# A change to a kernel

A Trainium2 kernel in Tile for eight cores. Each change is traced through the code before it is run; then its result is given, and at the end why.

## The inputs

From the reference program:

~~~python
kernel_name = 'mk_sandwich_d1_jaxref_r8_9905da'
_drawn_inputs = setup_float32
def setup_float32(seed: int=0):
    np.random.seed(seed)
    _w = jnp.asarray
    def _L0_attn_setup():
        import jax, jax.numpy as jnp
        import numpy as np
        B, N, D = (8, 256, 128)
        key = jax.random.key(0)
        k1, k2, k3, k4 = jax.random.split(key, 4)
        data = jax.random.normal(k1, (B, N, D), dtype=jnp.float32)
        W1 = jax.random.normal(k2, (1, D), dtype=jnp.float32) * 0.02
        b1 = jnp.zeros((D,), dtype=jnp.float32)
        W2 = jax.random.normal(k3, (2 * D, D), dtype=jnp.float32) * 0.02
        return {'data': data, 'W1': W1, 'b1': b1, 'W2': W2}
    _L0_attn_in = _L0_attn_setup()
    def _L0_ffn_setup():
        import jax, jax.numpy as jnp
        import numpy as np
        D_IN, D_HID = (128, 512)
        def _ternary(key, shape):
            return jax.random.randint(key, shape, -1, 2).astype(jnp.float32)
        def _tlin(x, w, s):
            return jnp.einsum('bsi,oi->bso', x, w) * s
        key = jax.random.key(0)
        ks = jax.random.split(key, 12)
        inv = lambda fan: 1.0 / np.sqrt(fan).astype(np.float32)
        return {'x': jax.random.normal(ks[0], (4, 256, D_IN), dtype=jnp.float32), 'w1_w': _ternary(ks[1], (D_HID, D_IN)), 'w1_s': jax.random.uniform(ks[2], (D_HID,), dtype=jnp.float32) * inv(D_IN), 'w2_w': _ternary(ks[3], (D_HID, D_IN)), 'w2_s': jax.random.uniform(ks[4], (D_HID,), dtype=jnp.float32) * inv(D_IN), 'h1_w': _ternary(ks[5], (D_HID, D_HID)), 'h1_s': jax.random.uniform(ks[6], (D_HID,), dtype=jnp.float32) * inv(D_HID), 'h2_w': _ternary(ks[7], (D_HID, D_HID)), 'h2_s': jax.random.uniform(ks[8], (D_HID,), dtype=jnp.float32) * inv(D_HID), 'w3_w': _ternary(ks[9], (D_IN, D_HID)), 'w3_s': jax.random.uniform(ks[10], (D_IN,), dtype=jnp.float32) * inv(D_HID)}
    _L0_ffn_in = _L0_ffn_setup()
    _d = {'L0_attn_data': _L0_attn_in['data'], 'L0_attn_W1': _L0_attn_in['W1'], 'L0_attn_b1': _L0_attn_in['b1'], 'L0_attn_W2': _L0_attn_in['W2'], 'L0_ffn_w1_w': _L0_ffn_in['w1_w'], 'L0_ffn_w1_s': _L0_ffn_in['w1_s'], 'L0_ffn_w2_w': _L0_ffn_in['w2_w'], 'L0_ffn_w2_s': _L0_ffn_in['w2_s'], 'L0_ffn_h1_w': _L0_ffn_in['h1_w'], 'L0_ffn_h1_s': _L0_ffn_in['h1_s'], 'L0_ffn_h2_w': _L0_ffn_in['h2_w'], 'L0_ffn_h2_s': _L0_ffn_in['h2_s'], 'L0_ffn_w3_w': _L0_ffn_in['w3_w'], 'L0_ffn_w3_s': _L0_ffn_in['w3_s']}
    _x0 = _d['L0_attn_data']
    _d['L0_attn_data'] = jax.random.normal(jax.random.fold_in(jax.random.key(0), 1), (2, 1024, 128), dtype=_x0.dtype)
    del _x0
    return _d
def setup_float32(seed=0):
    import zlib
    import numpy as np
    out = dict(_drawn_inputs(seed))
    spreads = {'L0_attn_b1': (0.0, 0.269)}
    factors = {}
    for name, (base, spread) in spreads.items():
        noise = np.random.default_rng([zlib.crc32(name.encode()), seed]).standard_normal(out[name].shape)
        drawn = base * np.exp(spread * noise) if base else spread * noise
        out[name] = jnp.asarray(drawn.astype(out[name].dtype))
    for name, factor in factors.items():
        out[name] = (out[name] * factor).astype(out[name].dtype)
    return out
def setup_inputs():
    return {k: jnp.asarray(v).astype(jnp.bfloat16) for k, v in setup_float32(0).items()}
~~~

## The kernel

This version passes the check below.

~~~python
import concourse.bass as bass
from concourse import mybir
from concourse.libnrt import PhysicalAddress, get_dma_mask_from_physical, logical_to_physical_core_id
BF = mybir.dt.bfloat16
F32 = mybir.dt.float32
ACT = mybir.ActivationFunctionType
OP = mybir.AluOpType
ET = mybir.EngineType
LNEXP = "natural_log_exp_and_others"
def input_shard_spec():
    ax = ("core_a", "core_b", "hbm")
    spec = {"L0_attn_data": ("core_a", None, None)}
    for n in ("w1", "w2", "h1", "h2", "w3"):
        if n[0] == "h":
            spec["L0_ffn_%s_w" % n] = (("core_a", "core_b"), "hbm")
            spec["L0_ffn_%s_s" % n] = (("core_a", "core_b"),)
        else:
            spec["L0_ffn_%s_w" % n] = (ax, None)
            spec["L0_ffn_%s_s" % n] = (ax,)
    return spec
def kernel(tc, ins, outs):
    nc = tc.nc
    out = outs[0]
    data = ins["L0_attn_data"]
    with (
        tc.sbuf_pool(name="sb", bufs=1) as sb,
        tc.psum_pool(name="pt", bufs=2) as pt,
        tc.psum_pool(name="pm", bufs=6) as pm,
        tc.manual_schedule(engines={ET.PE, ET.Activation, ET.DVE, ET.Pool, ET.SP}),
    ):
        def T(shape, dt, name):
            return sb.tile(shape, dt, name=name)
        every = T([128, 2, 4, 2, 128], BF, "every")
        wall0 = T([128, 2, 8, 64], BF, "wall0")
        wall1 = T([128, 8, 256], BF, "wall1")
        wall2 = T([128, 8, 320], BF, "wall2")
        xa = T([128, 4, 2, 128], BF, "xa")
        sraw = T([64, 2], BF, "sraw")
        srah = T([128, 2], BF, "srah")
        s3 = T([16, 1], BF, "s3")
        w1rep = T([128, 128], BF, "w1rep")
        W2 = T([128, 2, 128], BF, "W2")
        b1b = T([128, 1], BF, "b1b")
        nat = {}
        for n, p, i in (("w1", 64, 128), ("w2", 64, 128), ("h1", 128, 256), ("h2", 128, 256), ("w3", 16, 512)):
            nat[n] = T([p, i], BF, "nat_" + n)
        col = lambda n: ins[n].rearrange("(p j) -> p j", j=1)
        rows = data[0].rearrange("(q p u) d -> p q u d", q=4, u=2)
        nc.sync.dma_start(out=xa[:, 0:2], in_=rows[:, 0:2])
        nc.scalar.dma_start(out=xa[:, 2:4], in_=rows[:, 2:4])
        nc.scalar.preload_act_table_set(LNEXP)
        nc.scalar.dma_start(out=sraw[:, 0:1], in_=col("L0_ffn_w1_s"))
        nc.scalar.dma_start(out=sraw[:, 1:2], in_=col("L0_ffn_w2_s"))
        nc.sync.dma_start(out=srah[:, 0:1], in_=col("L0_ffn_h1_s"))
        nc.sync.dma_start(out=w1rep[:], in_=ins["L0_attn_W1"][0:1, :].broadcast_to([128, 128]))
        nc.sync.dma_start(out=W2[:], in_=ins["L0_attn_W2"].rearrange("(h d) e -> d h e", h=2))
        nc.sync.dma_start(out=b1b[:], in_=col("L0_attn_b1"))
        ident = T([128, 128], BF, "ident")
        nc.gpsimd.memset(ident[:], 1.0)
        nc.gpsimd.affine_select(
            out=ident[:], in_=ident[:], pattern=[[-1, 128]], compare_op=OP.is_equal,
            fill=0.0, base=0, channel_multiplier=1,
        )
        for n in ("w1", "w2", "h1"):
            nc.gpsimd.dma_start(out=nat[n][:], in_=ins["L0_ffn_%s_w" % n][:, :])
        nc.gpsimd.dma_start(out=srah[:, 1:2], in_=col("L0_ffn_h2_s"))
        nc.gpsimd.dma_start(out=nat["h2"][:], in_=ins["L0_ffn_h2_w"][:, :])
        warm = T([128, 128], BF, "warm")
        nc.vector.memset(warm[:], 0.0)
        eps = T([128, 1], F32, "eps")
        nc.vector.memset(eps[:], 1e-5)
        onef = T([128, 1], F32, "onef")
        nc.vector.memset(onef[:], 1.0)
        nhalf = T([128, 2], F32, "nhalf")
        nc.vector.memset(nhalf[:], -0.5)
        ones = T([128, 128], BF, "ones")
        nc.vector.memset(ones[:], 1.0)
        nc.vector.memset(every[:], 0.0)
        pid = nc.vector.partition_id()
        g = pid % 4
        cen = T([128, 128], BF, "cen")
        nc.vector.tensor_scalar(cen[:], ident[:], 1.0 / 128, None, OP.subtract)
        pw = pm.tile([128, 512], F32, name="pm")
        def dummy(n):
            for _ in range(n):
                nc.tensor.matmul(pw[:, :128], warm[:], warm[:], start=True, stop=True)
        def dummy_on(src, n):
            for _ in range(n):
                nc.tensor.matmul(pw[:, :128], warm[:], src, start=True, stop=True)
        gp = nc.tensor.partition_id() % 4
        dummy(10)
        pw1 = pt.tile([128, 384], F32, name="pt")
        pw2 = pt.tile([128, 320], F32, name="pt")
        def wmm():
            for i, n in ((0, "w1"), (1, "w2")):
                nc.tensor.matmul(pw1[:, i * 64 : i * 64 + 64], nat[n][:], diag[:, i, :], start=True, stop=True)
            for b in range(2):
                nc.tensor.matmul(pw1[:, 128 + b * 128 : 256 + b * 128], nat["h1"][:, b * 128 : b * 128 + 128], diagh[:, 0, :], start=True, stop=True)
        def wmm2():
            for b in range(2):
                nc.tensor.matmul(pw2[:, b * 128 : b * 128 + 128], nat["h2"][:, b * 128 : b * 128 + 128], diagh[:, 1, :], start=True, stop=True)
            for ji in range(4):
                nc.tensor.matmul(pw2[:, 256 + ji * 16 : 272 + ji * 16], nat["w3"][:, ji * 128 : ji * 128 + 128], diag3[:], start=True, stop=True)
        def aggr(mv, s6):
            for t in range(mv.shape[1]):
                nc.vector.bn_aggr(out=mv[:, t, :], in_=s6[:, t, :])
        st = T([128, 8, 6], F32, "st")
        def bn(m):
            nc.vector.bn_stats(out=st[:, m, :], in_=xa[:, m // 2, m % 2, :])
        xo = T([128, 2, 128], BF, "xo")
        po = pm.tile([128, 2, 128], BF, name="pm")
        px = [pm.tile([128, 4, 128], BF, name="pm") for _ in range(2)]
        def tx(m):
            nc.tensor.transpose(px[m // 4][:, m % 4, :], xa[:, m // 2, m % 2, :], ident[:])
        perm = lambda a: a.rearrange("d u (p t) -> d t u p", t=2)
        flat = lambda a: a.rearrange("d t n -> d (t n)")
        spl = lambda a: a.rearrange("d t (u p) -> d t u p", u=2)
        for m in range(4):
            tx(m)
        xT = T([128, 8, 128], BF, "xT")
        bn(0)
        bn(1)
        nc.vector.tensor_copy(xo[:], xa[:, bass.ds(g, 1), :, :].rearrange("p q u d -> p (q u) d"))
        xp = T([128, 2, 128], BF, "xp")
        for u, eng in ((0, nc.sync), (1, nc.gpsimd)):
            for t in range(2):
                eng.dma_start(out=xp[u * 64 : u * 64 + 64, t, :], in_=xo[bass.ds(t, 64, step=2), u, :])
        nc.sync.dma_start(out=s3[:], in_=col("L0_ffn_w3_s"))
        nc.sync.dma_start(out=nat["w3"][:], in_=ins["L0_ffn_w3_w"][:, :])
        diagh = T([128, 2, 128], BF, "diagh")
        def mkdiagh(i):
            nc.gpsimd.tensor_tensor(diagh[:, i, :], ident[:], srah[:, i : i + 1].to_broadcast([128, 128]), OP.mult)
        mkdiagh(0)
        diag = T([64, 2, 64], BF, "diag")
        nc.gpsimd.tensor_tensor(
            diag[:], ident[0:64, None, 0:64].to_broadcast([64, 2, 64]),
            sraw[:, :, None].to_broadcast([64, 2, 64]), OP.mult,
        )
        mkdiagh(1)
        b1 = T([128, 1], F32, "b1")
        nc.gpsimd.tensor_copy(b1[:], b1b[:])
        tb = T([128, 1], F32, "tb")
        nc.gpsimd.tensor_scalar(tb[:], b1[:], -1.0, 20.0, OP.mult, OP.add)
        for m in range(2, 7):
            bn(m)
        for u in range(2):
            nc.tensor.transpose(po[:, u, :], xa[:, bass.ds(gp, 1), u, :].rearrange("p q d -> p (q d)"), ident[:])
        for m in range(4, 8):
            tx(m)
        xoT = T([128, 2, 128], BF, "xoT")
        nc.scalar.copy(spl(xoT[:]), perm(po[:]))
        nc.scalar.copy(xT[:, 0:4, :], px[0][:])
        pc = pm.tile([128, 256], F32, name="pm")
        nc.tensor.matmul(pc[:], cen[:], flat(xoT[:]), start=True, stop=True)
        nc.scalar.copy(xT[:, 4:8, :], px[1][:])
        dm = T([128, 8], F32, "dm")
        M2 = T([128, 8], F32, "M2")
        M2s = T([128, 8], F32, "M2s")
        xcT = T([128, 2, 128], BF, "xcT")
        nc.vector.tensor_copy(flat(xcT[:]), pc[:])
        bn(7)
        nc.vector.tensor_tensor(dm[:], st[:, :, 1], st[:, :, 4], OP.subtract)
        nc.vector.tensor_tensor(M2s[:], st[:, :, 2], st[:, :, 5], OP.add)
        dummy(6)
        R = T([128, 4, 512], BF, "R")
        ps = []
        for c in range(4):
            p = pm.tile([128, 2, 256], F32, name="pm")
            for u in range(2):
                nc.tensor.matmul(p[:, u, :], xT[:, 2 * c + u, :], flat(xcT[:]), start=True, stop=True)
            ps.append(p[:].rearrange("p u n -> p (u n)"))
        wmm()
        kw = T([128, 12], F32, "kw")
        own8 = lambda a: a.rearrange("p (q u) -> p q u", u=2)[:, bass.ds(g, 1), :].rearrange("p q u -> p (q u)")
        nc.vector.tensor_tensor(dm[:], dm[:], dm[:], OP.mult)
        nc.vector.scalar_tensor_tensor(M2[:], dm[:], 32.0, M2s[:], OP.mult, OP.add)
        nc.vector.tensor_scalar(kw[:, 0:8], M2[:], 1e-17, None, OP.max)
        nc.vector.tensor_scalar(kw[:, 8:10], own8(M2[:]), 1e-17, None, OP.max)
        nc.vector.tensor_scalar(kw[:, 10:12], own8(M2[:]), 1.0 / 128, 1e-5, OP.mult, OP.add)
        kl = T([128, 12], F32, "kl")
        kb = T([128, 12], BF, "kb")
        nc.scalar.activation(R[:, 0, :], ps[0], ACT.Relu)
        nc.scalar.activation(kl[:], kw[:], ACT.Ln)
        nc.scalar.activation(R[:, 1, 0:128], ps[1][:, 0:128], ACT.Relu)
        nc.scalar.activation(kb[:], kl[:], ACT.Exp, scale=-0.5)
        nc.scalar.activation(R[:, 1, 128:512], ps[1][:, 128:512], ACT.Relu)
        nc.scalar.activation(R[:, 2, :], ps[2], ACT.Relu)
        nc.vector.tensor_scalar(R[:, 3, :], ps[3], 0.0, None, OP.max)
        dk = T([128, 4, 128], BF, "dk")
        for i, eng in ((0, nc.vector), (2, nc.gpsimd)):
            eng.tensor_tensor(
                dk[:, i : i + 2, :], ident[:, None, :].to_broadcast([128, 2, 128]),
                kb[:, 8 + i : 10 + i, None].to_broadcast([128, 2, 128]), OP.mult,
            )
        nmean = T([128, 2], F32, "nmean")
        W2c = T([128, 2, 128], BF, "W2c")
        nc.vector.tensor_reduce(nmean[:], W2[:], axis=mybir.AxisListType.X, op=OP.add)
        nc.vector.tensor_scalar(nmean[:], nmean[:], 1.0 / 128, None, OP.mult)
        s6x = T([128, 2, 6], F32, "s6x")
        nc.vector.bn_stats(out=s6x[:, 0, :], in_=xp[:, 0, :])
        nc.gpsimd.tensor_tensor(W2c[:], W2[:], nmean[:, :, None].to_broadcast([128, 2, 128]), OP.subtract)
        diag3 = T([16, 16], BF, "diag3")
        nc.gpsimd.tensor_tensor(diag3[:], ident[0:16, 0:16], s3[:].to_broadcast([16, 16]), OP.mult)
        pcnt = pm.tile([128, 256], F32, name="pm")
        def cnt(c):
            for u in range(2):
                m = 2 * c + u
                nc.tensor.matmul(
                    pcnt[:], kb[:, m : m + 1].to_broadcast([128, 128]), R[:, c, u * 256 : u * 256 + 256],
                    start=m == 0, stop=m == 5,
                )
        dummy(4)
        for c in (0, 3, 1):
            cnt(c)
        pk = pm.tile([128, 2, 128], F32, name="pm")
        pr = pm.tile([128, 2, 128], F32, name="pm")
        nc.tensor.matmul(pk[:].rearrange("d u n -> d (u n)"), w1rep[:], dk[:, 0:2, :].rearrange("p t n -> p (t n)"), start=True, stop=True)
        cnt(2)
        nc.tensor.matmul(pr[:].rearrange("d u n -> d (u n)"), ones[:], dk[:, 2:4, :].rearrange("p t n -> p (t n)"), start=True, stop=True)
        wmm2()
        dummy(6)
        wk = T([128, 2, 128], F32, "wk")
        for t in range(2):
            nc.scalar.copy(spl(wk[:])[:, t], perm(pk[:])[:, t])
        wl1 = T([128, 384], BF, "wl1")
        nc.scalar.copy(wl1[:], pw1[:])
        zk = T([128, 256], F32, "zk")
        zc = T([128, 256], F32, "zc")
        ez = T([128, 256], F32, "ez")
        sp = T([128, 256], BF, "sp")
        ex = T([128, 256], BF, "ex")
        hv = lambda a, t: a[:, t * 128 : t * 128 + 128]
        for t in range(2):
            nc.vector.tensor_tensor(hv(zk, t), hv(pcnt, t), wk[:, t, :], OP.mult)
        for t in range(2):
            nc.vector.tensor_scalar(hv(zc, t), hv(zk, t), b1[:], 20.0, OP.add, OP.min)
            nc.scalar.activation(hv(ez, t), hv(zc, t), ACT.Exp)
        for t in range(2):
            nc.scalar.activation(hv(sp, t), hv(ez, t), ACT.Ln, bias=onef[:])
        lnT = T([128, 2, 128], BF, "lnT")
        nc.vector.tensor_tensor(spl(lnT[:]), spl(xcT[:]), perm(pr[:]), OP.mult)
        nc.vector.tensor_scalar(ex[:], zk[:], tb[:], tb[:], OP.max, OP.subtract)
        nc.vector.bn_stats(out=s6x[:, 1, :], in_=xp[:, 1, :])
        mvx = T([128, 2, 2], F32, "mvx")
        aggr(mvx, s6x)
        vv = T([128, 3, 2], F32, "vv")
        nc.vector.tensor_scalar(vv[:, 0, :], mvx[:, :, 1], 64.0, 64e-5, OP.mult, OP.add)
        wl2 = T([128, 320], BF, "wl2")
        py = [pm.tile([128, 128], F32, name="pm") for _ in range(2)]
        for t in range(2):
            nc.tensor.matmul(py[t][:], lnT[:, t, :], W2c[:, 0, :], start=True, stop=False)
        for t in range(2):
            nc.tensor.matmul(py[t][:], hv(ex, t), W2c[:, 1, :], start=False, stop=False)
            nc.tensor.matmul(py[t][:], hv(sp, t), W2c[:, 1, :], start=False, stop=True)
        dummy(14)
        H = range(2)
        with tc.collective(replica_groups=[list(range(8))], shared_outs=[every[:], wall0[:], wall1[:], wall2[:]], sems=5) as cc:
            cc.remote_dma_broadcast_einops(
                wall0[:], wl1[:, 0:128].rearrange("p (c o) -> p c o", c=2), remote_sem=cc.sems[4], repeat="R p c o -> S p c R o"
            )
            cc.remote_dma_broadcast_einops(wall1[:], wl1[:, 128:384], remote_sem=cc.sems[2], repeat="R p f -> S p R f")
            cc.wait_inc(cc.sems[4], 16, acquire=[wall0[:]])
            cc.wait_inc(cc.sems[2], 16, acquire=[wall1[:]])
            rr = T([128, 2, 2], F32, "rr")
            ry = rr[:, 0, :]
            r2 = T([128, 2], F32, "r2")
            la = T([128, 2], F32, "la")
            lb = T([128, 2], F32, "lb")
            cy = T([128, 2, 2], F32, "cy")
            c2, yy = cy[:, 0, :], cy[:, 1, :]
            v2 = T([128, 2], F32, "v2")
            scr = T([128, 2, 128], BF, "scr")
            sqr = T([128, 2, 128], BF, "sqr")
            col1 = lambda a, t: a[:, t : t + 1]
            for t in H:
                nc.scalar.activation(sqr[:, t, :], py[t][:], ACT.Square, scale=0.5**0.5, accum_out=col1(yy, t))
                nc.vector.scalar_tensor_tensor(
                    scr[:, t, :], xp[:, t, :], mvx[:, t, 0:1], py[t][:], OP.subtract, OP.mult, accum_out=col1(c2, t)
                )
                dummy_on(scr[:, t, :], 12)
            nc.scalar.activation(la[:], yy, ACT.Ln, scale=1.0 / 64, bias=eps[:])
            nc.scalar.activation(ry, la[:], ACT.Exp, scale=-0.5)
            nc.scalar.activation(rr[:, 1, :], la[:], ACT.Exp, scale=-1.0)
            nc.scalar.copy(wl2[:], pw2[:])
            cc.remote_dma_broadcast_einops(wall2[:], wl2[:], remote_sem=cc.sems[3], repeat="R p f -> S p R f")
            cc.wait_inc(cc.sems[3], 16, acquire=[wall2[:]])
            nc.vector.tensor_tensor(vv[:, 1:3, :], cy[:], rr[:], OP.mult)
            nc.vector.tensor_reduce(v2[:], vv[:].rearrange("p k t -> p t k"), axis=mybir.AxisListType.X, op=OP.add)
            nc.scalar.activation(lb[:], v2[:], ACT.Ln, scale=1.0 / 64)
            nc.scalar.activation(r2[:], lb[:], ACT.Exp, scale=-0.5)
            nc.scalar.preload_act_table(ACT.Silu)
            x1 = [T([128, 128], F32, "x1%d" % t) for t in H]
            for t in H:
                nc.vector.scalar_tensor_tensor(x1[t][:], py[t][:], ry[:, t : t + 1], xp[:, t, :], OP.mult, OP.add)
            l2T, ln2, p2 = [], [], []
            for t in H:
                l = T([128, 128], BF, "ln2%d" % t)
                nc.vector.tensor_scalar(l[:], x1[t][:], mvx[:, t, 0:1], r2[:, t : t + 1], OP.subtract, OP.mult)
                ln2.append(l)
                p = pm.tile([128, 128], BF, name="pm")
                nc.tensor.transpose(p[:], l[:], ident[:])
                p2.append(p)
            for t in H:
                lt = T([128, 128], BF, "l2T%d" % t)
                nc.vector.tensor_copy(lt[:], p2[t][:])
                l2T.append(lt)
            def hblk(w, ji, jo):
                return w[:, 2 * jo + ji // 2, (ji % 2) * 128 : (ji % 2) * 128 + 128]
            def zmm(dst_, c, j, t):
                nc.tensor.matmul(dst_, wall0[:, c, 2 * j : 2 * j + 2, :].rearrange("p r o -> p (r o)"), l2T[t][:], start=True, stop=True)
            hs, zz = [], []
            for t in H:
                pa_ = (pt if t == 0 else pm).tile([128, 2, 128], F32, name="pt" if t == 0 else "pm")
                pb_ = pm.tile([128, 2, 128], F32, name="pm")
                pc_ = (pt if t == 0 else pm).tile([128, 4, 128], F32, name="pt" if t == 0 else "pm")
                for j in range(2):
                    zmm(pa_[:, j, :], 0, j, t)
                for j in range(2):
                    zmm(pb_[:, j, :], 1, j, t)
                for c in range(2):
                    for j in range(2):
                        zmm(pc_[:, 2 * c + j, :], c, 2 + j, t)
                zz.append(((pa_[:], pb_[:]), (pc_[:, 0:2, :], pc_[:, 2:4, :])))
            for t in H:
                h = T([128, 4, 128], BF, "h%d" % t)
                for v, (z1, z2) in enumerate(zz[t]):
                    sl = T([128, 2, 128], F32, "sl%d%d" % (t, v))
                    parts = ((0, 1), (1, 2)) if t == 0 and v == 0 else ((0, 2),)
                    for a, b in parts:
                        nc.scalar.activation(sl[:, a:b, :], z1[:, a:b, :], ACT.Silu)
                    for a, b in parts:
                        nc.vector.tensor_tensor(h[:, 2 * v + a : 2 * v + b, :], sl[:, a:b, :], z2[:, a:b, :], OP.mult)
                hs.append(h)
            nc.scalar.preload_act_table(ACT.Gelu)
            w3v = wall2[:, :, 256:320].rearrange("p r (j o) -> p j r o", j=4)
            w3m = T([128, 4], F32, "w3m")
            w3c = T([128, 4, 8, 16], BF, "w3c")
            nc.vector.tensor_reduce(w3m[:], w3v, axis=mybir.AxisListType.XY, op=OP.add)
            nc.vector.tensor_scalar(w3m[:], w3m[:], 1.0 / 128, None, OP.mult)
            for j in range(4):
                nc.vector.tensor_scalar(w3c[:, j], w3v[:, j], w3m[:, j : j + 1], None, OP.subtract)
            yf = T([128, 2], F32, "yf")
            rf = T([128, 2], F32, "rf")
            fscr = T([128, 2, 129], BF, "fscr")
            def w3mm(t, h):
                pf = pm.tile([128, 129], F32, name="pm")
                nc.vector.memset(pf[:, 128:129], (128 * 1e-5) ** 0.5)
                for ji in range(4):
                    nc.tensor.matmul(pf[:, :128], h[:, ji, :], w3c[:, ji].rearrange("p r o -> p (r o)"), start=ji == 0, stop=ji == 3)
                return pf
            def fstat(t):
                nc.scalar.activation(fscr[:, t, :], pfs[t][:], ACT.Square, scale=128**-0.5, accum_out=col1(yf, t))
                nc.gpsimd.tensor_tensor(col1(rf, t), col1(yf, t), nhalf[:, 0:1], OP.pow)
            pfs = []
            for n, w in (("h1", wall1), ("h2", wall2)):
                nh = []
                for t in H:
                    last = n == "h2" and t == 1
                    chunks = ((0, 2), (2, 1), (3, 1)) if last else ((0, 2), (2, 2))
                    cuts = (0, 1, 2, 4) if n == "h1" and t == 0 else (0, 4) if last else (0, 2, 4)
                    h = T([128, 4, 128], BF, n + "o%d" % t)
                    ps_ = [pm.tile([128, k, 128], F32, name="pm") for _, k in chunks]
                    for lo, hi in zip(cuts, cuts[1:]):
                        jis = range(lo, hi)
                        for p, (j0, k) in zip(ps_, chunks):
                            for j in range(k):
                                for ji in jis:
                                    nc.tensor.matmul(
                                        p[:, j, :], hblk(w, ji, j0 + j), hs[t][:, ji, :],
                                        start=j == 0 and ji == 0, stop=j == k - 1 and ji == 3,
                                    )
                            if last and j0 == 0:
                                pfs.append(w3mm(0, nh[0]))
                    for p, (j0, k) in zip(ps_, chunks):
                        nc.scalar.activation(h[:, j0 : j0 + k, :], p[:], ACT.Gelu)
                        if last and j0 == 0:
                            fstat(0)
                    nh.append(h)
                hs = nh
            pfs.append(w3mm(1, hs[1]))
            fstat(1)
            dst = out[:, :, :].rearrange("b (q k t u) d -> t k (b q) (u d)", q=2, k=128, t=2)
            mines = []
            for t in H:
                mine = T([128, 128], BF, "mine%d" % t)
                nc.vector.scalar_tensor_tensor(mine[:], pfs[t][:, :128], col1(rf, t), x1[t][:], OP.mult, OP.add)
                mines.append(mine)
            for arm in tc.SwitchCoreId([ET.Pool]):
                rank = arm.logical % 8
                root = logical_to_physical_core_id(arm.logical - rank, arm.node_id_4, trn_type="TRN2")
                pa = PhysicalAddress.from_phys(root, node_id=arm.node_id_4)
                free = get_dma_mask_from_physical(int(arm) % 128, root)
                mask, n = 0, 0
                for e in range(16):
                    if free >> e & 1 and n < 8:
                        mask, n = mask | 1 << e, n + 1
                for t in H:
                    for u in range(2):
                        cc.remote_dma(
                            every[rank % 2 * 64 : rank % 2 * 64 + 64, t, rank // 2, u, :], mines[t][u * 64 : u * 64 + 64, :],
                            remote_sem=cc.sems[t], pid=pa.pnc, routing_id=pa.rid, dma_engine_mask=mask,
                        )
                if rank == 0:
                    for t in H:
                        cc.wait_inc(cc.sems[t], 128, acquire=[every[:, t]])
            for t in H:
                nc.sync.dma_start(out=dst[t], in_=every[:, t].rearrange("p r u d -> p r (u d)"))
~~~

## The check

Each version is built for the chip and then run in the instruction-level simulator with its race detector on. The run must end, and the outputs must be finite and agree with the reference within bounds. A version can fail by a data race, a semaphore race, a deadlock, NaN or inf, wrong values, a read of memory that it has not written, or a refusal by the build. The simulator fills memory that was never written with NaN and refuses most reads of bytes that still belong to an earlier tile. Tile gives a tile its slot at its first write; tiles of one tag take their slots in the order in which the code first writes them, while other ready work may be reordered; a deadlock over slots is found when the kernel is built.

## Change 1, to the kernel above

~~~diff
--- before.py
+++ after.py
@@ -350,7 +350,7 @@
                 return pf
             def fstat(t):
                 nc.scalar.activation(fscr[:, t, :], pfs[t][:], ACT.Square, scale=128**-0.5, accum_out=col1(yf, t))
-                nc.gpsimd.tensor_tensor(col1(rf, t), col1(yf, t), nhalf[:, 0:1], OP.pow)
+                nc.gpsimd.tensor_scalar(col1(rf, t), col1(yf, t), -0.5, None, OP.pow)
             pfs = []
             for n, w in (("h1", wall1), ("h2", wall2)):
                 nh = []
~~~

### Trace

1. The diff has one hunk, inside `fstat(t)`.
   - `nc.gpsimd.tensor_tensor(col1(rf, t), col1(yf, t), nhalf[:, 0:1], OP.pow)` becomes `nc.gpsimd.tensor_scalar(col1(rf, t), col1(yf, t), -0.5, None, OP.pow)`.
   - It touches `rf` and `yf`, both `[128, 2]` F32 in SBUF with `bufs=1`, one column each, and drops the read of `nhalf`.
   - No PSUM bank, semaphore or tag changes.

2. Argument order. The kernel's own call `nc.vector.tensor_scalar(cen[:], ident[:], 1.0 / 128, None, OP.subtract)` fixes the positions: out, in, first scalar, second scalar, first op. In the new call these are `rf` column, `yf` column, -0.5, `None`, `OP.pow`. One operation is given for one scalar, so the form is well made.

3. Operand sense. Does the new form compute base to the power of scalar, or the reverse? In `tensor_scalar(..., 1.0 / 128, None, OP.subtract)` the data stands first and the scalar second, since `cen` must be identity minus 1/128 (a sign flip there would flip `xcT`). By that order the result is `yf ** -0.5`. The old form had `yf` first and `nhalf` second, with `nc.vector.memset(nhalf[:], -0.5)`, so it is the same function. -0.5 is exact in fp32, and an instruction immediate is fp32, so the exponent is bit-identical.

4. Values.
   - `fscr` comes from Square with `scale=128**-0.5` over 129 columns. Column 128 is `memset(pf[:, 128:129], (128 * 1e-5) ** 0.5)`, which contributes 128e-5/128 = 1e-5.
   - So `yf` is the mean square plus 1e-5, strictly positive, and the power is finite. For a mean square of 0 the result would be about 316.
   - The only question is whether the matmuls on `pf[:, :128]` disturb column 128. That code is unchanged, and the matmuls write only columns 0 to 127.

5. Engine and memory legality. Both operands are SBUF F32 `[128, 1]` slices, so the Trainium skill's PSUM page, which bars GpSimd from PSUM, is not broken: `pfs[t]` is read by ScalarE and VectorE only. Pool already runs `tensor_scalar` with immediates on F32 `[128, 1]` in `nc.gpsimd.tensor_scalar(tb[:], b1[:], -1.0, 20.0, OP.mult, OP.add)`, and already runs `OP.pow` in the old line. Is the pair, `pow` with an immediate on Pool, accepted? The Trainium skill does not say. Each half is exercised by printed lines, yet the combination is new, so this stays as the residual doubt.

6. Ordering, t = 0.
   - `fstat(0)` runs in the h2, t = 1 pass at `j0 == 0`, after `pfs.append(w3mm(0, nh[0]))`, so `pfs[0]` exists. ScalarE writes `yf[:, 0:1]` through `accum_out`, and Pool reads that column.
   - This read-after-write across engines is visible in the operands, and Tile derives the wait from the access of `yf`. The new call carries the same `yf` read and `rf` write.

7. Ordering, t = 1. After `pfs.append(w3mm(1, hs[1]))`, `fstat(1)` writes `yf[:, 1:2]` and Pool writes `rf[:, 1:2]`. The two Pool calls touch different columns and neither reads the other's output. VectorE then reads `col1(rf, t)` in the `mine` instruction, a tracked dependency on Pool's write.

8. The removed read. Did Pool's need for `nhalf` carry any other ordering? That memset was an early VectorE instruction, before `memset(ones)`. The wait it gave covered only VectorE work up to that point. Any later Pool access to VectorE data, such as `nmean`, has its own operand dependency. In `SwitchCoreId` the sends read `mines`, written by VectorE, and that too is an operand of `cc.remote_dma`.

9. `nhalf` is now written and never read. An unread tile causes no read of unwritten bytes, and with one buffer and a single writer it frees or holds 8 bytes per partition without anyone waiting for its slot. No space sum grows.

10. Neighbours on Pool: before `fstat(0)` stands the `diag3` product, and after `fstat(1)` the switch arms with their sends. None reads `rf`, so the Q7-to-Q7 hazard of consecutive Pool instructions has no pair here.

11. Weighing: no race, semaphore or slot changes, and the arithmetic is the same. The riskiest new access is Pool's `tensor_scalar` read of `yf`, closed by `accum_out=col1(yf, t)` just above it. The one open fault is a build refusal of `pow` with an immediate on Pool. The forecast is a pass.

Verdict before the run: it passes the check (chance of passing: 88 in 100).

### Result

The version was refused by the build.

~~~text
AssertionError: tensor_scalar on nc.gpsimd: op0=pow and op1=bypass must each be one of bypass, add, subtract, mult, max, min, is_equal, is_gt, is_ge, is_le, is_lt, the Pool engine's TENSOR_SCALAR op set (neuron-cc: NCC_IXCG966 "Instruction engine check failed (Pool)"; a bit-vector op pair is a Vector-engine-only form there, NCC_IBIR766). not_equal and the bit-vector ops run on nc.vector.tensor_scalar; divide, pow, mod and abs_max on neither engine's tensor_scalar
~~~

## Why change 1 failed

Another version passed the same check. Against the failing version:

~~~diff
--- before.py
+++ after.py
@@ -350,7 +350,7 @@
                 return pf
             def fstat(t):
                 nc.scalar.activation(fscr[:, t, :], pfs[t][:], ACT.Square, scale=128**-0.5, accum_out=col1(yf, t))
-                nc.gpsimd.tensor_scalar(col1(rf, t), col1(yf, t), -0.5, None, OP.pow)
+                nc.gpsimd.tensor_tensor(col1(rf, t), col1(yf, t), nhalf[:, 0:1], OP.pow)
             pfs = []
             for n, w in (("h1", wall1), ("h2", wall2)):
                 nh = []
@@ -404,4 +404,7 @@
                     for t in H:
                         cc.wait_inc(cc.sems[t], 128, acquire=[every[:, t]])
             for t in H:
-                nc.sync.dma_start(out=dst[t], in_=every[:, t].rearrange("p r u d -> p r (u d)"))
+                for i, eng in ((0, nc.sync), (1, nc.scalar)):
+                    eng.dma_start(
+                        out=dst[t][:, 2 * i : 2 * i + 2, :], in_=every[:, t, 2 * i : 2 * i + 2].rearrange("p r u d -> p r (u d)")
+                    )
~~~

The build stops at the changed line `nc.gpsimd.tensor_scalar(col1(rf, t), col1(yf, t), -0.5, None, OP.pow)`. The message reports it as `op0=pow and op1=bypass`: the call gives no second op (its `None` is the second scalar), and the message shows that op as bypass, which is on the allowed list, so `pow` alone is at fault. The rule comes from the message: on `nc.gpsimd`, each op of `tensor_scalar` must be bypass, add, subtract, mult, max, min or one of five comparisons. It adds that `pow` runs on neither engine's `tensor_scalar`, so the same call on `nc.vector` would be refused too (not run).

The arithmetic plays no part. Both forms ask for `yf` to the power -0.5, and the operands, `[128, 1]` F32 columns in SBUF, are not named in the message.

The first hunk of the passing version cures the fault. It restores `nc.gpsimd.tensor_tensor(col1(rf, t), col1(yf, t), nhalf[:, 0:1], OP.pow)`, a different instruction whose use of `pow` the build accepts, with the exponent read from the `nhalf` tile filled by `nc.vector.memset(nhalf[:], -0.5)`. The check is not evaded, since the refused instruction is gone.

On a chip. The build refuses this version, so no program exists and nothing reaches a chip.

The trace in hindsight. Step 5 went wrong. It posed the right question, "is the pair, `pow` with an immediate on Pool, accepted?", and then let it rest on "Each half is exercised by printed lines". The halves do not add up to the whole: the `tb` line shows `tensor_scalar` on Pool with `OP.mult` and `OP.add`, and the old line shows `OP.pow` in `tensor_tensor`. Neither shows that the two instructions share one op set. Step 5 also described the doubt as one about an immediate, while the message objects to the op whatever the scalar is.

A hint was printed: the kernel keeps a whole tile, `nhalf`, only to supply the constant -0.5 to this `pow`, where an immediate would be simpler. That hint does not prove the rule, but it called for more doubt than step 11 gave.

Step 11 did name the refusal as the one open fault, yet ranked a pass above it. Steps 2 to 4 and 6 to 10 concern form, values and order, and the message contradicts none of them. Step 10's list of neighbours leaves out the three broadcasts that the code places between the `diag3` product and `fstat(0)`; they name neither `rf` nor `yf`, so its conclusion holds.

To carry over. When a change moves an operation from `tensor_tensor` to `tensor_scalar` on Pool, check that the op belongs to that instruction's own op set; `pow` accepted in one is no evidence for the other.
